# A change to a kernel

A Trainium2 kernel in Tile. Each change is traced through the code before it is run; then its result is given, and at the end why.

## The inputs

From the reference program:

~~~python
kernel_name = 'mk_macaron_d1_jaxref_r4_f4f024'
~~~

The reference program's inputs, by name, type and shape:

~~~text
L0_attn_x: float32 [4, 2048, 256]
L0_attn_ln1_w: float32 [256]
L0_attn_qw: float32 [256, 256]
L0_attn_kw: float32 [256, 256]
L0_attn_vw: float32 [256, 256]
L0_attn_bw: float32 [256, 8]
L0_attn_aw: float32 [256, 8]
L0_attn_A_log: float32 [8]
L0_attn_dt_bias: float32 [8]
L0_attn_gw: float32 [256, 256]
L0_attn_onorm_w: float32 [32]
L0_attn_ow: float32 [256, 256]
L0_attn_ln2_w: float32 [256]
L0_attn_fcw: float32 [256, 1024]
L0_attn_pw: float32 [1024, 256]
L0_ffn_router_w: float32 [8, 256]
L0_ffn_wg: float32 [8, 256, 1024]
L0_ffn_wu: float32 [8, 256, 1024]
L0_ffn_wd: float32 [8, 1024, 256]
~~~

## The kernel

This version passes the check below. Parts that the changes do not touch are left out, as marked.

~~~python
from contextlib import ExitStack
import numpy as np
import concourse.bass as bass
import concourse.tile as tile
from concourse import mybir
from concourse._compat import with_exitstack
F32 = mybir.dt.float32
BF16 = mybir.dt.bfloat16
I32 = mybir.dt.int32
AF = mybir.ActivationFunctionType
ALU = mybir.AluOpType
AX = mybir.AxisListType
PSUM = bass.MemoryType.PSUM
DRAM = bass.MemoryType.DRAM
P = 128
B = 4
C = 32
GC = 4
D = 256
H = 8
HD = 32
E = 8
FF = 1024
LN_EPS = 1e-5
RMS_EPS = 1e-6
RSQRT_MAGIC = float(0x5F3759DF)
_COLS = {}
_W = 0
for _n, _w in (
    ("ident", P), ("blk", P), ("after", P), ("upto", P), ("prior", P), ("mle", C), ("eye", C), ("rev8", E),
    ("before", P), ("iota", P), ("below", C),
):
    _COLS[_n] = (_W, _W + _w)
    _W += _w
_KEPT = _COLS["before"][0]
_PLACE = _W
_PLACES = 64
_FIND = _W + 4 * _PLACES
_STEPS = 60
_FINDS = 2 * P + E + _STEPS
def constants():
    p = np.arange(P)
    b, t = p // C, p % C
    same = b[:, None] == b[None, :]
    c = {
        "ident": np.eye(P),
        "blk": same,
        "before": same & (t[:, None] < t[None, :]),
# ... lines 49 to 66 left out
    steps = [k << b for b in range(28, -1, -2) for k in range(4)]
    find = (
        p[:, None] // k == p[None, :] // k, p[:, None] < p[None, :], p[:, None] == k * np.arange(E),
        np.broadcast_to(np.array(steps, np.int32).view(np.float32), (P, _STEPS)),
    )
    out[:, _FIND:] = np.concatenate(find, axis=1)
    return out
def bc(ap, axes, shape):
    for a in axes:
        ap = ap.unsqueeze(a)
    return ap.to_broadcast(list(shape))
@with_exitstack
def macaron_kernel(
    ctx: ExitStack,
    tc: tile.TileContext,
    x, ln1_w, qw, kw, vw, bw, aw, A_log, dt_bias, gw, onorm_w, ow, ln2_w, fcw, pw,
    router_w, wg, wu, wd, consts, out,
):
    nc = tc.nc
    T = x.shape[1]
    NCH = T // C
    NG = NCH // GC
    N = B * T
    CAP = max(1, int(1.25 * N / E))
    NT = -(-CAP // P)
    HC = NCH // 2
    assert NT * P == CAP and NCH == _PLACES
    xf, outf = (a.rearrange("b t d -> (b t) d") for a in (x, out))
    cpool = ctx.enter_context(tc.tile_pool(name="consts", bufs=1))
    dram = ctx.enter_context(tc.tile_pool(name="scratch", bufs=1, space=DRAM))
    cst = cpool.tile([P, _KEPT], F32, name="cst")
    nc.sync.dma_start(out=cst, in_=consts[:, :_KEPT])
    K = {n: cst[:, lo:hi] for n, (lo, hi) in _COLS.items() if hi <= _KEPT}
    ident = K["ident"]
    before16 = cpool.tile([P, P], BF16, name="before16")
    blk16 = cpool.tile([P, P], BF16, name="blk16")
    iota16 = cpool.tile([P, P], BF16, name="iota16")
    ident16 = cpool.tile([P, P], BF16, name="ident16")
    below16 = cpool.tile([P, C], BF16, name="below16")
    with tc.tile_pool(name="cst_b", bufs=1) as bp:
        brief = bp.tile([P, _W - _KEPT], F32, name="cst_b")
# ... lines 108 to 110 left out
        nc.vector.tensor_copy(blk16, K["blk"])
        nc.vector.tensor_copy(ident16, K["ident"])
    rw = cpool.tile([P, 2, E], F32, name="rw")
    with tc.tile_pool(name="rwp", bufs=1) as rp, tc.tile_pool(name="rwps", bufs=1, space=PSUM) as rps:
        rw_raw = rp.tile([E, D], F32, name="rw_raw")
        nc.sync.dma_start(out=rw_raw, in_=router_w)
        rwt = rps.tile([P, 2, E], F32, name="rwt")
        for k in range(2):
            nc.tensor.transpose(rwt[:, k, :], rw_raw[:, k * P : (k + 1) * P], ident[:E, :E])
        nc.vector.tensor_copy(rw, rwt)
    def rsqrt(pool, y, a, n, tag):
        half = pool.tile([P, n], F32, tag=f"rsq_h{tag}", name="rsq_h")
        w = pool.tile([P, n], F32, tag=f"rsq_w{tag}", name="rsq_w")
        nc.vector.tensor_scalar(y.bitcast(I32), a.bitcast(I32), -0.5, RSQRT_MAGIC, ALU.mult, ALU.add)
        nc.vector.tensor_scalar(half, a, -0.5, None, ALU.mult)
        for _ in range(3):
            nc.vector.tensor_tensor(w, y, y, ALU.mult)
            nc.vector.tensor_tensor(w, w, half, ALU.mult)
            nc.vector.scalar_tensor_tensor(y, w, 1.5, y, ALU.add, ALU.mult)
    def load_group(xt, g, rows):
        for b in range(B):
            r0 = b * T + g * GC * C
            nc.sync.dma_start(
                out=xt[b * C : (b + 1) * C, :, :],
                in_=rows[r0 : r0 + GC * C, :].rearrange("(c t) d -> t c d", t=C),
            )
    def store_group(rows, xt, g):
        for b in range(B):
            r0 = b * T + g * GC * C
            nc.sync.dma_start(
                out=rows[r0 : r0 + GC * C, :].rearrange("(c t) d -> t c d", t=C),
                in_=xt[b * C : (b + 1) * C, :, :],
            )
    def top2(pool, logits, W):
        n = logits.shape[1]
        TE = [P, n, E]
        def t(shape, name):
            return pool.tile(shape, F32, tag=f"t2_{name}", name=name)
# ... lines 149 to 157 left out
        for k in range(2):
# ... lines 159 to 164 left out
            if k == 0:
                nc.vector.scalar_tensor_tensor(pr, ohk, -2.0, pr, ALU.mult, ALU.add)
            oh.append(ohk)
            mk.append(mxk)
        den = t([P, n], "den")
        nc.vector.tensor_tensor(den, mk[0], mk[1], ALU.add)
# ... lines 171 to 176 left out
    def first_norm(brief, W, xn_d):
        MC = 8
        xc, nc_ = (a.rearrange("(p c) d -> p c d", p=P) for a in (xf, xn_d))
        logits = brief.tile([P, NCH, E], F32, name="logits")
        with tc.tile_pool(name="in", bufs=3) as ip, tc.tile_pool(name="in_t", bufs=3, space=PSUM) as tps, tc.tile_pool(
            name="in_l", bufs=2, space=PSUM
        ) as lps:
            some = [MC // 2] * 2
            c0 = 0
            for IC in some + [MC] * ((NCH - 2 * MC) // MC) + some:
                xt = ip.tile([P, MC, D], F32, name="xt_in")[:, :IC, :]
                nc.sync.dma_start(out=xt, in_=xc[:, c0 : c0 + IC, :])
                st = ip.tile([P, MC, 6], F32, name="in_st")
                mv = ip.tile([P, MC, 2], F32, name="in_mv")[:, :IC, :]
# ... lines 191 to 193 left out
                ve = ip.tile([P, MC], F32, name="in_ve")[:, :IC]
                nc.vector.tensor_scalar(ve, mv[:, :, 1], LN_EPS, None, ALU.add)
                r = ip.tile([P, MC], F32, name="in_r")[:, :IC]
                rsqrt(ip, r, ve, IC, "in")
                nm = ip.tile([P, MC], F32, name="in_nm")[:, :IC]
                nc.vector.scalar_tensor_tensor(nm, mv[:, :, 0], -1.0, r, ALU.mult, ALU.mult)
                xn = ip.tile([P, MC, D], F32, name="in_xn")[:, :IC, :]
                for c in range(IC):
                    if c % 2:
                        nc.scalar.activation(
                            xn[:, c, :], xt[:, c, :], AF.Identity, scale=r[:, c : c + 1], bias=nm[:, c : c + 1]
                        )
                    else:
                        nc.vector.tensor_scalar(
                            xn[:, c, :], xt[:, c, :], mv[:, c, 0:1], r[:, c : c + 1], ALU.subtract, ALU.mult
                        )
                nc.sync.dma_start(out=nc_[:, c0 : c0 + IC, :], in_=xn)
                pl = lps.tile([P, MC, E], F32, name="pl_in")[:, :IC, :]
                for c in range(0, IC, 2):
                    tp = tps.tile([P, 2, 2, P], F32, name="tp_in")
                    for i in range(2):
                        for k in range(2):
                            nc.tensor.transpose(tp[:, i, k, :], xn[:, c + i, k * P : (k + 1) * P], ident)
                    xnT = ip.tile([P, 2, 2, P], F32, name="in_xnT")
                    nc.scalar.copy(xnT, tp)
                    for i in range(2):
                        for k in range(2):
                            nc.tensor.matmul(
                                pl[:, c + i, :], xnT[:, i, k, :], rw[:, k, :], start=(k == 0), stop=(k == 1)
                            )
                nc.scalar.copy(logits[:, c0 : c0 + IC, :], pl)
                c0 += IC
                if c0 % (2 * MC) == 0:
# ... lines 227 to 229 left out
    def load_expert(wp, e):
        wg_e = wp.tile([P, 2, FF], F32, name="wg_e")
        wu_e = wp.tile([P, 2, FF], F32, name="wu_e")
        wd_e = wp.tile([P, FF // P, D], F32, name="wd_e")
        behind(nc.sync.dma_start(out=wg_e, in_=wg[e].rearrange("(k p) f -> p k f", p=P)))
        behind(nc.sync.dma_start(out=wu_e, in_=wu[e].rearrange("(k p) f -> p k f", p=P)))
        behind(nc.sync.dma_start(out=wd_e, in_=wd[e].rearrange("(k p) d -> p k d", p=P)))
        return wg_e, wu_e, wd_e
    def route(brief, m, W, wp, ready):
        aM = brief.tile([P, E, NCH], BF16, name=f"aM_{m}")
        bM = brief.tile([P, E, NCH], BF16, name=f"bM_{m}")
        wM = [brief.tile([P, E, NCH], BF16, name=f"wM{k}_{m}") for k in range(3)]
        assert NCH <= 256
        ET = [P, E, NCH]
        by_row = m == 1
        with tc.tile_pool(name=f"route{m}", bufs=1) as rp, tc.tile_pool(
            name=f"route_b{m}", bufs=2
        ) as rb, tc.tile_pool(name=f"route_ps{m}", bufs=1, space=PSUM) as ps, tc.tile_pool(
            name=f"route_pb{m}", bufs=2, space=PSUM
        ) as psb:
            find = rp.tile([P, _FINDS], F32, name="find")
            nc.sync.dma_start(out=find, in_=consts[:, _FIND:])
            expert16 = rp.tile([P, P], BF16, name="expert16")
            nc.vector.tensor_copy(expert16, find[:, :P])
            ahead16 = rp.tile([P, P], BF16, name="ahead16")
            nc.vector.tensor_copy(ahead16, find[:, P : 2 * P])
            first = find[:, 2 * P : 2 * P + E]
            steps = find[:, 2 * P + E :].bitcast(I32)
            ones16 = rp.tile([P, P], BF16, name="ones16")
            nc.vector.memset(ones16, 1.0)
            on = rp.tile([P, 2, E, NCH], F32, name="on")
            nc.gpsimd.memset(on, 1.0)
            nc.gpsimd.memset(on[:, :, :, 0:1], 0.0)
            rest = W
            for k in range(3):
                nc.scalar.copy(wM[k], rest)
                if k < 2:
                    less = rp.tile(ET, F32, name=f"less{k}")
# ... lines 268 to 270 left out
            WL = rp.tile([P, N // 16], F32, name="WL")
            nc.sync.dma_start(out=WL, in_=wl_d.rearrange("e (k p) c -> (e k) (p c)", k=P // E))
            ready.extend(load_expert(wp, e) for e in range(2))
            if by_row:
                for c in range(0, N, N // 8):
                    behind(nc.sync.dma_start(out=x1_d[c : c + N // 8, :], in_=xf[c : c + N // 8, :]))
            tl = rp.tile([P, 1], I32, name="tl")
            nc.vector.memset(tl, 0)
            for n in range(_STEPS // 4):
                cand = rb.tile([P, 4], I32, tag="cand", name="cand")
# ... lines 281 to 283 left out
                cnt = rb.tile([P, 3], F32, tag="cnt", name="cnt")
                for k in range(3):
                    over = rb.tile([P, N // 16], BF16, tag="over", name="over")
# ... lines 287 to 290 left out
                cnt16 = rb.tile([P, 3], BF16, tag="cnt16", name="cnt16")
                nc.vector.tensor_scalar(cnt16, cnt, -256.0, None, ALU.add)
                pc = psb.tile([P, 3], F32, tag="pc", name="pc")
                nc.tensor.matmul(pc, expert16, cnt16, start=True, stop=True)
                nc.vector.scalar_tensor_tensor(
                    cand[:, 1:].bitcast(F32), pc, float(CAP - 256 * P // E), cand[:, 1:].bitcast(F32),
                    ALU.is_ge, ALU.mult,
                )
                tl = rb.tile([P, 1], I32, tag="tl", name="tl")
                nc.vector.tensor_reduce(tl.bitcast(F32), cand.bitcast(F32), AX.X, ALU.max)
            PE3 = [P, 3, E]
            t3 = rp.tile(PE3, BF16, name="t3")
            tf = [rp.tile([P, E], F32, name=f"tf{k}") for k in range(2)]
# ... lines 304 to 308 left out
            p3 = psb.tile(PE3, F32, tag="pc", name="p3")
            nc.tensor.matmul(
                p3.rearrange("p k e -> p (k e)"), ones16, t3.rearrange("p k e -> p (k e)"), start=True, stop=True
            )
            thr = rp.tile([P, E], F32, name="thr")
            nc.vector.tensor_reduce(thr, p3.rearrange("p k e -> p e k"), AX.X, ALU.add)
            above = rp.tile(ET, F32, name="above")
            equal = rp.tile(ET, BF16, name="equal")
            upto = rp.tile([P, 2, E, NCH], F32, name="upto")
            eq_c = rp.tile(ET, F32, name="eq_c")
# ... lines 319 to 321 left out
            if by_row:
                nc.scalar.copy(eq_c, equal)
            else:
                pt = psb.tile(ET, F32, tag="pc", name="pt")
                nc.tensor.matmul(pt.rearrange(flat), blk16, equal.rearrange(flat), start=True, stop=True)
                nc.scalar.copy(eq_c, pt)
            nc.vector.tensor_tensor(above, W, thr_b, ALU.is_gt)
            if not by_row:
                pe = psb.tile(ET, F32, tag="pc", name="pe")
                nc.tensor.matmul(pe.rearrange(flat), before16, equal.rearrange(flat), start=True, stop=True)
            for k, x_ in enumerate((above, eq_c)):
                nc.vector.tensor_tensor_scan(
# ... lines 334 to 336 left out
            last16 = rp.tile([P, E], BF16, name="last16")
            nc.vector.tensor_copy(last16, upto[:, 0, :, NCH - 1])
            last_e = rp.tile([P, E], BF16, name="last_e")
            last = rp.tile([P, E], F32, name="last")
            po = ps.tile(PE3, F32, name="po")
            nc.tensor.matmul(po[:, 0, :], ahead16, last16, start=True, stop=True)
            nc.tensor.matmul(po[:, 1, :], ones16, last16, start=True, stop=True)
            if by_row:
                nc.vector.tensor_copy(last_e, upto[:, 1, :, NCH - 1])
                nc.tensor.matmul(po[:, 2, :], ahead16, last_e, start=True, stop=True)
            else:
                nc.vector.tensor_copy(last, upto[:, 1, :, NCH - 1])
                nc.tensor.matmul(po[:, 2, :], K["prior"], last, start=True, stop=True)
            nc.vector.tensor_tensor(eq_c, upto[:, 1], eq_c, ALU.subtract)
            if not by_row:
                nc.vector.tensor_tensor(eq_c, eq_c, pe, ALU.add)
            off = rp.tile(PE3, F32, name="off")
            nc.vector.tensor_copy(off, po)
            more = rp.tile([P, E], F32, name="more")
            nc.vector.scalar_tensor_tensor(more, off[:, 1], -float(CAP), off[:, 2], ALU.add, ALU.add)
            nc.vector.tensor_tensor(eq_c, eq_c, bc(more, [2], ET), ALU.add)
            kept = rp.tile(ET, F32, name="kept")
            nc.vector.scalar_tensor_tensor(kept, eq_c, 0.0, equal, ALU.is_lt, ALU.mult)
            nc.vector.scalar_tensor_tensor(kept, eq_c, float(CAP + 1), kept, ALU.add, ALU.mult)
            pm = rp.tile(ET, F32, name="pm")
# ... lines 362 to 364 left out
            pmi = rp.tile(ET, I32, name="pmi")
            nc.vector.tensor_scalar(pmi, pm, -1.0, None, ALU.add)
            ai = rp.tile(ET, I32, name="ai")
            nc.vector.tensor_scalar(ai, pmi, P - 1, None, ALU.bitwise_and)
            nc.vector.tensor_copy(aM, ai)
            bi = rp.tile(ET, I32, name="bi")
# ... lines 371 to 373 left out
    def places(rp, m):
        lo = _PLACE + 2 * (m - 1) * NCH
        place = rp.tile([P, 2 * NCH], F32, name="place")
        nc.sync.dma_start(out=place, in_=consts[:, lo : lo + 2 * NCH])
        place16 = rp.tile([P, 2, NCH], BF16, name="place16")
        nc.vector.tensor_copy(place16.rearrange("p a c -> p (a c)"), place)
        return place16
    def experts(m, wp, ready, place16, aM, bM, wM, xn_d, acc):
        with tc.tile_pool(name=f"ex{m}", bufs=2) as ep, tc.tile_pool(name=f"ex_g{m}", bufs=4) as gp, tc.tile_pool(
            name=f"ex_ps{m}", bufs=2, space=PSUM
        ) as ps, tc.tile_pool(name=f"ex_p1{m}", bufs=1, space=PSUM) as ps1:
            for e in range(E):
                wg_e, wu_e, wd_e = ready[e] if e < len(ready) else load_expert(wp, e)
                bb = ep.tile([P, NCH, 5, NT], BF16, name="bb")
                SH = [P, NCH, NT]
                one = ep.tile(SH, BF16, name="one")
                nc.vector.tensor_tensor(
                    one, bc(bM[:, e, :], [2], SH), bc(iota16[:, :NT], [1], SH), ALU.is_equal
                )
                for k, of in enumerate((place16[:, 0], place16[:, 1], *(w[:, e, :] for w in wM))):
                    nc.vector.tensor_tensor(bb[:, :, k, :], one, bc(of, [2], SH), ALU.mult)
                pi = ps1.tile([P, 5, NT], F32, name="pi")
                for hf in range(NCH // HC):
                    oa = ep.tile([P, HC, P], BF16, name="oa")
                    nc.vector.tensor_tensor(
                        oa, bc(aM[:, e, hf * HC : (hf + 1) * HC], [2], [P, HC, P]),
                        bc(iota16, [1], [P, HC, P]), ALU.is_equal,
                    )
                    for c in range(HC):
                        cc = hf * HC + c
                        nc.tensor.matmul(pi, oa[:, c, :], bb[:, cc, :, :], start=(cc == 0), stop=(cc == NCH - 1))
                pis = ep.tile([P, 5, NT], F32, name="pis")
                nc.vector.tensor_copy(pis, pi)
                idx = ep.tile([P, NT], I32, name="idx")
                nc.vector.scalar_tensor_tensor(idx, pis[:, 0, :], float(P), pis[:, 1, :], ALU.mult, ALU.add)
                ws = ep.tile([P, NT], F32, name="ws")
                nc.vector.tensor_tensor(ws, pis[:, 3, :], pis[:, 4, :], ALU.add)
                nc.vector.tensor_tensor(ws, ws, pis[:, 2, :], ALU.add)
                xT = ep.tile([P, 2, CAP], F32, name="xT")
                for t in range(NT):
                    xg = gp.tile([P, D], F32, name="xg")
                    nc.gpsimd.indirect_dma_start(
                        out=xg, out_offset=None, in_=xn_d[:],
                        in_offset=bass.IndirectOffsetOnAxis(ap=idx[:, t : t + 1], axis=0),
                    )
                    tp = ps1.tile([P, 2, P], F32, name="tpx")
                    for k in range(2):
                        nc.tensor.transpose(tp[:, k, :], xg[:, k * P : (k + 1) * P], ident)
                    nc.vector.tensor_copy(xT[:, :, t * P : (t + 1) * P], tp)
                for t0 in range(0, NT, 4):
                    nt = min(4, NT - t0)
                    n = nt * P
                    cols = slice(t0 * P, t0 * P + n)
                    hT = ep.tile([P, FF // P, 4 * P], F32, name="hT")
                    for f in range(FF // P):
                        fs = slice(f * P, (f + 1) * P)
                        pg = ps.tile([P, 4 * P], F32, name="pg")
                        pu = ps.tile([P, 4 * P], F32, name="pu")
                        for k in range(2):
                            nc.tensor.matmul(pg[:, :n], wg_e[:, k, fs], xT[:, k, cols], start=(k == 0), stop=(k == 1))
                        for k in range(2):
                            nc.tensor.matmul(pu[:, :n], wu_e[:, k, fs], xT[:, k, cols], start=(k == 0), stop=(k == 1))
                        sg = ep.tile([P, 4 * P], F32, name="sg")
                        nc.scalar.activation(sg[:, :n], pg[:, :n], AF.Silu)
                        nc.vector.tensor_tensor(hT[:, f, :n], sg[:, :n], pu[:, :n], ALU.mult)
                    for t in range(t0, t0 + nt):
                        po = ps.tile([P, D], F32, name="po")
                        for f in range(FF // P):
                            nc.tensor.matmul(
                                po, hT[:, f, (t - t0) * P : (t - t0 + 1) * P], wd_e[:, f, :],
                                start=(f == 0), stop=(f == FF // P - 1),
                            )
                        eo = gp.tile([P, D], F32, name="eo")
                        nc.scalar.activation(eo, po, AF.Identity, scale=ws[:, t : t + 1])
                        nc.gpsimd.indirect_dma_start(
                            out=acc[:], out_offset=bass.IndirectOffsetOnAxis(ap=idx[:, t : t + 1], axis=0),
                            in_=eo, in_offset=None, compute_op=ALU.add,
                        )
    def attention(x1_d, logits, xn_d, x2_d):
        GH = GC * H
        CH = [P, GC, H]
        CHI = [P, GC, H, C]
        HF = C // 2
        with ExitStack() as st:
            def pool(name, bufs, **kw):
                return st.enter_context(tc.tile_pool(name=f"at_{name}", bufs=bufs, **kw))
            wp, p1, p2, p3, p4 = pool("w", 1), pool("1", 1), pool("2", 2), pool("3", 3), pool("4", 4)
            p5, p6 = pool("5", 5), pool("6", 6)
            pv = pool("v", 12)
            pj = pool("pj", 2, space=PSUM)
            tpp = pool("tp", 2, space=PSUM)
            mp = pool("m", 2, space=PSUM)
            chp = pool("ch", 2, space=PSUM)
            wk = wp.tile([P, 2, 4 * D], F32, name="wk")
# ... lines 468 to 471 left out
            wba = wp.tile([P, 2, 2 * H], F32, name="wba")
            for j, w in enumerate((bw, aw)):
                nc.sync.dma_start(out=wba[:, :, j * H : (j + 1) * H], in_=w.rearrange("(k p) f -> p k f", p=P))
            wo = wp.tile([P, 2, D], F32, name="wo")
            nc.sync.dma_start(out=wo, in_=ow.rearrange("(k p) f -> p k f", p=P))
            wf = wp.tile([P, 2, FF], F32, name="wf")
            nc.sync.dma_start(out=wf, in_=fcw.rearrange("(k p) f -> p k f", p=P))
            wpj = wp.tile([P, FF // P, D], F32, name="wpj")
            nc.sync.dma_start(out=wpj, in_=pw.rearrange("(k p) d -> p k d", p=P))
            n1 = wp.tile([P, 2], F32, name="n1")
            n2 = wp.tile([P, 2], F32, name="n2")
# ... lines 483 to 485 left out
            on = wp.tile([P, 1], F32, name="on")
# ... lines 487 to 493 left out
            nA = wp.tile([P, H], F32, name="nA")
# ... lines 495 to 497 left out
            dtb = wp.tile([P, H], F32, name="dtb")
            nc.sync.dma_start(out=dtb, in_=dt_bias.partition_broadcast(P))
            def by_sequence(out, lhsT, rhs, first):
                for b in range(B):
                    q = slice(b * C, (b + 1) * C)
                    nc.tensor.matmul(
                        out[q], lhsT[q], rhs[q], start=first, stop=True, skip_group_check=True
                    )
            def newton(p, y, a, n, tag):
                w = p.tile([P, n], F32, tag=f"nw_{tag}", name="nw")
                nc.vector.tensor_scalar(y.bitcast(I32), a.bitcast(I32), -0.5, RSQRT_MAGIC, ALU.mult, ALU.add)
                for half, add in ((-3 / 16, 9 / 16), (64 / 9, -10 / 3)):
                    nc.vector.scalar_tensor_tensor(w, y, half, y, ALU.mult, ALU.mult)
                    nc.vector.tensor_tensor(w, w, a, ALU.mult)
                    nc.vector.scalar_tensor_tensor(w if add < 0 else y, w, add, w if add < 0 else y, ALU.add, ALU.mult)
                nc.vector.scalar_tensor_tensor(y, w, 5.0, y, ALU.add, ALU.mult)
            def stats(xt, c, mv):
                sx = p4.tile([P, 6], F32, tag="ln_st", name="ln_st")
                nc.vector.bn_stats(sx, xt[:, c, :])
                nc.vector.bn_aggr(mv[:, c, :], sx)
            def transposed(src, dst):
                tp = tpp.tile([P, 2, P], F32, tag="tp", name="tp")
                for k in range(2):
                    nc.tensor.transpose(tp[:, k, :], src[:, k * P : (k + 1) * P], ident)
                with urgent():
                    nc.scalar.copy(dst, tp)
            def urgent():
                return tc.high_priority(offset=2000)
            def first():
                return tc.high_priority(offset=1000)
            live = {}
            def stage_load(g):
                G = live[g] = {}
                xt = G["xt"] = p5.tile([P, GC, D], F32, tag="xt", name="xt")
                load_group(xt, g, x1_d)
                mv = G["mv"] = p6.tile([P, GC, 2], F32, tag="mv", name="mv")
                yield 0, 6
# ... lines 535 to 537 left out
                vv = p5.tile([P, 2, GC], F32, tag="vv", name="vv")
                r = G["r"] = p6.tile([P, 2, GC], F32, tag="r", name="r")
# ... lines 540 to 542 left out
                nm = G["nm"] = p6.tile([P, GC], F32, tag="nm", name="nm")
                nc.vector.scalar_tensor_tensor(nm, mv[:, :, 0], -1.0, r[:, 0, :], ALU.mult, ALU.mult)
                yield 0, 0.4, False, 1.8
            def stage_proj(g):
                G = live[g]
                xt, mv, r = G["xt"], G["mv"], G["r"]
                kq = G["kq"] = p2.tile([P, GC, 2, H, HD], F32, tag="kq", name="kq")
                ba = G["ba"] = p2.tile([P, GC, 2, H], F32, tag="ba", name="ba")
                vg = G["vg"] = []
                yield 0, 0.2
                for c in range(GC):
                    hh = p3.tile([P, D], F32, tag="hh", name="hh")
# ... lines 555 to 558 left out
                    hT = p3.tile([P, 2, P], F32, tag="hT", name="hT")
                    transposed(hh, hT)
                    yield 0.25, 0.7
                    vg.append(pv.tile([P, 2, H, HD], F32, tag="vg", name="vg"))
                    for j, dst in ((0, kq[:, c]), (1, vg[c])):
                        pp = pj.tile([P, 2 * D], F32, tag="pj", name="pp")
                        for k in range(2):
                            nc.tensor.matmul(
                                pp, hT[:, k, :], wk[:, k, j * 2 * D : (j + 1) * 2 * D],
                                start=(k == 0), stop=(k == 1),
# ... lines 569 to 573 left out
                    pb = tpp.tile([P, 2 * H], F32, tag="tp", name="pb")
                    for k in range(2):
                        nc.tensor.matmul(pb, hT[:, k, :], wba[:, k, :], start=(k == 0), stop=(k == 1))
                    nc.scalar.copy(ba[:, c].rearrange("p a h -> p (a h)"), pb)
                    yield 0.4, 0
            def stage_prep(g):
                G = live[g]
                kq, ba = G["kq"], G["ba"]
                be = p2.tile(CH, F32, tag="be", name="be")
                nc.scalar.activation(be, ba[:, :, 0, :], AF.Exp, scale=-1.0)
                za = p1.tile(CH, F32, tag="za", name="za")
                ea = p1.tile(CH, F32, tag="ea", name="ea")
# ... lines 586 to 593 left out
                with first():
                    sa = p1.tile(CH, F32, tag="sa", name="sa")
# ... lines 596 to 599 left out
                with first():
                    s2 = p1.tile(CH, F32, tag="s2", name="s2")
                    nc.vector.tensor_tensor(s2, sa, sa, ALU.mult)
                    qa = p1.tile(CH, F32, tag="qa", name="qa")
# ... lines 604 to 609 left out
                with first():
# ... lines 611 to 613 left out
                    gg = p1.tile(CH, F32, tag="gg", name="gg")
                    nc.vector.tensor_tensor(gg, za, bc(nA, [1], CH), ALU.mult)
                yield 0, 0.2, False, 1.4, True
                gm = p1.tile(CHI, F32, tag="gm", name="gm")
                for c in range(GC):
                    nc.gpsimd.tensor_tensor(gm[:, c], bc(gg[:, c], [2], [P, H, C]), bc(K["mle"], [1], [P, H, C]), ALU.mult)
                ss = p1.tile([P, GC, 2, H], F32, tag="ss", name="ss")
                for c in range(GC):
                    sq = p3.tile([P, 2, H, C], F32, tag="kqT", name="sq")
# ... lines 623 to 628 left out
                pe = tpp.tile([P, 2, GH], F32, tag="tp", name="pe")
                ggf = gg.rearrange("p c h -> p (c h)")
                nc.tensor.matmul(pe[:, 0, :], K["upto"], ggf, start=True, stop=True)
                nc.tensor.matmul(pe[:, 1, :], K["blk"], ggf, start=True, stop=True)
                eG = p2.tile([P, 2, GC, H], F32, tag="eG", name="eG")
                nc.scalar.activation(eG.rearrange("p a c h -> p a (c h)"), pe, AF.Exp)
                ed = p1.tile([P, GH, C], F32, tag="ed", name="ed")
                for i in range(2):
                    hs = slice(i * GH // 2, (i + 1) * GH // 2)
                    pd = mp.tile([P, GH // 2, C], F32, tag="m", name="pd")
                    nc.tensor.matmul(
                        pd.rearrange("p a i -> p (a i)"), K["after"],
                        gm.rearrange("p c h i -> p (c h) i")[:, hs].rearrange("p a i -> p (a i)"),
                        start=True, stop=False,
                    )
                    nc.tensor.matmul(pd, ident16, bc(below16, [1], [P, GH // 2, C]), start=False, stop=True)
                    nc.scalar.activation(ed[:, hs], pd, AF.Exp)
                    yield 1.1, 0.2
                nc.vector.tensor_scalar(ss, ss, RMS_EPS, None, ALU.add)
                rk = G["rk"] = p4.tile([P, GC, 2, H], F32, tag="rk", name="rk")
# ... lines 649 to 652 left out
                for c in range(GC):
                    hs = slice(c * H, (c + 1) * H)
                    nc.gpsimd.tensor_tensor(ed[:, hs], ed[:, hs], bc(be[:, c], [2], [P, H, C]), ALU.mult)
                yield 0, 0.8, False, 2.0, True
                KP = G["KP"] = p2.tile([P, GC, H, 2, C], F32, tag="KP", name="KP")
                WQD = G["WQD"] = p2.tile([P, GC, H, 3, C], F32, tag="WQD", name="WQD")
                A = p1.tile([P, GC, H, C], F32, tag="A", name="A")
# ... lines 660 to 662 left out
                for c in range(GC + 1):
                    if c < GC:
                        kqT.append(p3.tile([P, 2, H, C], F32, tag="kqT", name="kqT"))
# ... lines 666 to 674 left out
                    pg = mp.tile([P, H, 2, C], F32, tag="m", name="pgk")
# ... lines 676 to 684 left out
                X = p1.tile([P, C * C], F32, tag="gm", name="X")
# ... lines 686 to 703 left out
                for j in range(1, C - 1):
                    n = C - 1 - j
                    tm = p1.tile([P, C * C // 4], F32, tag="tm", name="tm")
# ... lines 707 to 719 left out
                XT = G["XT"] = p2.tile([P, GC, H, C], F32, tag="XT", name="XT")
# ... lines 721 to 725 left out
                for c in range(GC):
                    pW = mp.tile([P, H, C], F32, tag="m", name="pW")
# ... lines 728 to 732 left out
            def stage_chain(g):
                G = live[g]
                vg, XT, WQD, KP = (G[n] for n in ("vg", "XT", "WQD", "KP"))
                HH = H // 2
                xt, r, nm = (G[n] for n in ("xt", "r", "nm"))
                O = p1.tile([P, GC, H, HD], F32, tag="O", name="O")
                os_ = p1.tile([P, GC, H], F32, tag="os", name="os_")
                for c in range(GC):
                    pc = [chp.tile([P, HH, 3, C], F32, tag="ch", name="pc") for _ in range(2)]
# ... lines 742 to 747 left out
                    for f in range(2):
                        for i in range(HH):
                            by_sequence(pc[f][:, i], live["S", f][:, i, :], WQD[:, c, f * HH + i], False)
                        Z.append(p2.tile([P, HH, C], F32, tag=f"Z{f}", name="Z"))
# ... lines 752 to 754 left out
                    for f in range(2):
                        for i in range(HH):
                            by_sequence(pc[f][:, i, 1:], Z[f][:, i, :], KP[:, c, f * HH + i], False)
                        OS = p2.tile([P, HH, 2, C], F32, tag=f"S{f}", name="OS")
                        with urgent():
                            nc.vector.transpose(OS, pc[f][:, :, 1:])
                        live["S", f] = OS[:, :, 1]
                        out_c.append(OS[:, :, 0])
                        yield 0.5, 0.15, True, 0.5, True
                    so = p2.tile([P, H, HD], F32, tag="so", name="so")
# ... lines 765 to 771 left out
                ro = p2.tile(CH, F32, tag="ro", name="ro")
# ... lines 773 to 778 left out
                x1 = G["x1"] = p2.tile([P, GC, D], F32, tag="x1", name="x1")
                sx = G["sx"] = p2.tile([P, GC], F32, tag="sx", name="sx")
                for c in range(GC):
# ... lines 782 to 784 left out
                    oT = p3.tile([P, 2, P], F32, tag="hT", name="oT")
# ... lines 786 to 790 left out
                    pp = tpp.tile([P, D], F32, tag="tp", name="ppo")
                    for k in range(2):
                        nc.tensor.matmul(pp, oT[:, k, :], wo[:, k, :], start=(k == 0), stop=(k == 1))
                    with urgent():
                        nc.vector.scalar_tensor_tensor(x1[:, c, :], pp, 0.5, x1[:, c, :], ALU.mult, ALU.add)
                    junk = p2.tile([P, D], F32, tag="so", name="junk")
                    nc.scalar.activation(junk, x1[:, c, :], AF.Square, accum_out=sx[:, c : c + 1])
                    yield 0.86, 0.2, False, 0.42, True
            def stage_out(g):
                G = live[g]
                xt, x1, sx = (G[n] for n in ("xt", "x1", "sx"))
                nc.vector.tensor_scalar(sx, sx, 1.0 / D, RMS_EPS, ALU.mult, ALU.add)
                rx = p2.tile([P, GC], F32, tag="rx", name="rx")
                newton(p2, rx, sx, GC, "x")
                for c in range(GC):
                    nc.gpsimd.tensor_tensor(xt[:, c, :], xt[:, c, :], x1[:, c, :], ALU.add)
                yield 0, 1.2, False, 1.8
                mv = p2.tile([P, GC, 2], F32, tag="mv2", name="mv2")
                for c0 in range(0, GC, 2):
                    hT2 = p2.tile([P, 2, 2 * P], F32, tag="hT2", name="hT2")
                    for i in range(2):
                        c = c0 + i
                        hh = p3.tile([P, D], F32, tag="hh", name="hh2")
# ... lines 814 to 817 left out
                    mT = p1.tile([P, FF // P, 2 * P], F32, tag="mT", name="mT")
                    for f in range(0, FF // P, 2):
                        pm_ = pj.tile([P, 2, 2 * P], F32, tag="pj", name="pm_")
                        for i in range(2):
                            for k in range(2):
                                nc.tensor.matmul(
                                    pm_[:, i, :], wf[:, k, (f + i) * P : (f + i + 1) * P], hT2[:, k, :],
                                    start=(k == 0), stop=(k == 1),
# ... lines 826 to 830 left out
                    for i in range(2):
                        c = c0 + i
                        py = pj.tile([P, D], F32, tag="pj", name="py")
                        for f in range(FF // P):
                            nc.tensor.matmul(
                                py, mT[:, f, i * P : (i + 1) * P], wpj[:, f, :],
                                start=(f == 0), stop=(f == FF // P - 1),
                            )
                            if f % 2 == 1 and f < FF // P - 1:
                                yield 0.86, 0
                        with urgent():
# ... lines 842 to 845 left out
                ve = p2.tile([P, GC], F32, tag="ve", name="ve")
                nc.vector.tensor_scalar(ve, mv[:, :, 1], LN_EPS, None, ALU.add)
                r3 = p2.tile([P, GC], F32, tag="r3", name="r3")
                newton(p2, r3, ve, GC, "r")
                nm3 = p2.tile([P, GC], F32, tag="nm3", name="nm3")
                nc.vector.scalar_tensor_tensor(nm3, mv[:, :, 0], -1.0, r3, ALU.mult, ALU.mult)
                yield 0, 0.5, False, 1.6
                xn = p1.tile([P, GC, D], F32, tag="xn", name="xn")
                for c in range(GC):
# ... lines 855 to 858 left out
                    xnT = p3.tile([P, 2, P], F32, tag="hT", name="xnT")
                    transposed(xn[:, c, :], xnT)
                    yield 0.25, 0.7
                    pl = tpp.tile([P, E], F32, tag="tp", name="pl")
                    for k in range(2):
                        nc.tensor.matmul(pl, xnT[:, k, :], rw[:, k, :], start=(k == 0), stop=(k == 1))
                    nc.scalar.copy(logits[:, g * GC + c, :], pl)
                    yield 0.4, 0.3
                store_group(xn_d, xn, g)
                del live[g]
            plans = {}
            def weave(stages, period):
                now = since = 0.0
                small = False
                last = len(stages) - 1
                taken = set()
                def vector(t, work, urgent):
                    n, k = round(10 * work), round(10 * t)
                    while n > 0:
# ... lines 878 to 889 left out
                while done[last] < NG - 1:
                    for i, (begin, n, stage, held) in enumerate(stages):
                        g = done[i] + 1
                        if todo[i] or g == NG or (i and done[i - 1] < g):
                            continue
                        if all(done[j] >= g - b for j, b in held):
                            known = plans.get(stage)
                            todo[i] = [now, 0.0, n, stage(g), known, plans.setdefault(stage, []), 0]
                    ready = [i for i, t in enumerate(todo) if t and t[0] <= now]
                    if not ready:
                        now = min(t[0] for t in todo if t)
                        continue
                    turn = small if now - since < (1.6 if small else 2.4) else not small
                    def rank(i):
                        t = todo[i]
                        coming = t[4][t[6]] if t[4] and t[6] < len(t[4]) else (0, 0, False)
                        due = (done[i] + 1 + stages[i][0]) * period + t[1]
                        return bool(coming[0]) and 1 + (coming[2] != turn), due
                    i = min(ready, key=rank)
                    t = todo[i]
                    step = next(t[3], None)
                    if step is None:
                        todo[i] = None
                        done[i] += 1
                        continue
                    pe, wait, is_small, work, urgent = (*step, *(False, 0, False)[len(step) - 2 :])
                    step = (pe, wait + work, is_small)
                    if t[4] is None:
                        t[5].append(step)
                    t[6] += 1
                    if step[0] and is_small != small:
                        small, since = not small, now
                        now += 0.2
                    now += step[0]
                    begin = now if step[0] else t[0]
                    end = vector(begin, work, urgent)
                    t[0] = (begin if urgent is None else end) + wait
                    total = sum(x[0] + x[1] for x in t[4]) if t[4] else t[2]
                    t[1] += (step[0] + step[1]) / total * t[2]
            for f in range(2):
                live["S", f] = p2.tile([P, H // 2, 2, C], F32, tag=f"S{f}", name="S0")[:, :, 1]
# ... lines 931 to 937 left out
            )
            with tc.manual_schedule(engines={mybir.EngineType.PE}):
                weave(stages, 78)
    keep = ctx.enter_context(tc.tile_pool(name="keep", bufs=1))
    xn1 = dram.tile([N, D], F32, name="xn1")
    xn2 = dram.tile([N, D], F32, name="xn2")
    x1_d = dram.tile([N, D], F32, name="x1_d")
    wl_d = dram.tile([E, P, NCH], F32, name="wl_d")
    with tc.tile_pool(name="brief1", bufs=1) as brief:
        W = brief.tile([P, E, NCH], F32, name="W1")
        first_norm(brief, W, xn1)
        with tc.tile_pool(name="ex_w1", bufs=2) as wp, tc.tile_pool(name="place1", bufs=1) as rp:
            ready, place16 = [], places(rp, 1)
            found = route(brief, 1, W, wp, ready)
            experts(1, wp, ready, place16, *found, xn1, x1_d)
    logits2 = keep.tile([P, NCH, E], F32, name="logits2")
    attention(x1_d, logits2, xn2, outf)
    with tc.tile_pool(name="brief2", bufs=1) as brief:
        W = brief.tile([P, E, NCH], F32, name="W2")
        with tc.tile_pool(name="top2", bufs=1) as pool:
            top2(pool, logits2, W)
        with tc.tile_pool(name="ex_w2", bufs=2) as wp, tc.tile_pool(name="place2", bufs=1) as rp:
            ready, place16 = [], places(rp, 2)
            found = route(brief, 2, W, wp, ready)
            experts(2, wp, ready, place16, *found, xn2, outf)
_INS = [
    "L0_attn_x", "L0_attn_ln1_w", "L0_attn_qw", "L0_attn_kw", "L0_attn_vw", "L0_attn_bw", "L0_attn_aw",
    "L0_attn_A_log", "L0_attn_dt_bias", "L0_attn_gw", "L0_attn_onorm_w", "L0_attn_ow", "L0_attn_ln2_w",
    "L0_attn_fcw", "L0_attn_pw", "L0_ffn_router_w", "L0_ffn_wg", "L0_ffn_wu", "L0_ffn_wd",
]
def kernel(**inputs):
# ... lines 969 to 973 left out
    for name, a in given:
        a = np.ascontiguousarray(a)
        arrays[f"in_{name}_dram"] = a
        args.append(
            nc.dram_tensor(f"in_{name}_dram", a.shape, mybir.dt.from_np(a.dtype), kind="ExternalInput").ap()
        )
    shape = tuple(inputs["L0_attn_x"].shape)
    out = nc.dram_tensor("out_0_dram", shape, F32, kind="ExternalOutput").ap()
# ... lines 982 to 986 left out
~~~

## The check

Each version is built for the chip and then run in the instruction-level simulator with its race detector on. The run must end, and the outputs must be finite and agree with the reference within bounds. A version can fail by a data race, a semaphore race, a deadlock, NaN or inf, wrong values, a read of memory that it has not written, or a refusal by the build. The simulator fills memory that was never written with NaN and refuses most reads of bytes that still belong to an earlier tile. Tile gives a tile its slot at its first write; tiles of one tag take their slots in the order in which the code first writes them, while other ready work may be reordered; a deadlock over slots is found when the kernel is built.

## Change 1, to the kernel above

~~~diff
--- before.py
+++ after.py
@@ -89,7 +89,7 @@
     N = B * T
     CAP = max(1, int(1.25 * N / E))
     NT = -(-CAP // P)
-    HC = NCH // 2
+    HC = NCH // 4
     assert NT * P == CAP and NCH == _PLACES
     xf, outf = (a.rearrange("b t d -> (b t) d") for a in (x, out))
     cpool = ctx.enter_context(tc.tile_pool(name="consts", bufs=1))
@@ -382,8 +382,8 @@
         with tc.tile_pool(name=f"ex{m}", bufs=2) as ep, tc.tile_pool(name=f"ex_g{m}", bufs=4) as gp, tc.tile_pool(
             name=f"ex_ps{m}", bufs=2, space=PSUM
         ) as ps, tc.tile_pool(name=f"ex_p1{m}", bufs=1, space=PSUM) as ps1:
-            for e in range(E):
-                wg_e, wu_e, wd_e = ready[e] if e < len(ready) else load_expert(wp, e)
+            slots = {}
+            def one_hot(e):
                 bb = ep.tile([P, NCH, 5, NT], BF16, name="bb")
                 SH = [P, NCH, NT]
                 one = ep.tile(SH, BF16, name="one")
@@ -392,16 +392,22 @@
                 )
                 for k, of in enumerate((place16[:, 0], place16[:, 1], *(w[:, e, :] for w in wM))):
                     nc.vector.tensor_tensor(bb[:, :, k, :], one, bc(of, [2], SH), ALU.mult)
-                pi = ps1.tile([P, 5, NT], F32, name="pi")
+                parts = []
                 for hf in range(NCH // HC):
-                    oa = ep.tile([P, HC, P], BF16, name="oa")
+                    oa = ep.tile([P, HC, P], BF16, name="oa", bufs=4)
                     nc.vector.tensor_tensor(
                         oa, bc(aM[:, e, hf * HC : (hf + 1) * HC], [2], [P, HC, P]),
                         bc(iota16, [1], [P, HC, P]), ALU.is_equal,
                     )
-                    for c in range(HC):
-                        cc = hf * HC + c
-                        nc.tensor.matmul(pi, oa[:, c, :], bb[:, cc, :, :], start=(cc == 0), stop=(cc == NCH - 1))
+                    parts.append(oa)
+                slots[e] = bb, parts
+            def find(e):
+                bb, parts = slots[e]
+                pi = ps1.tile([P, 5, NT], F32, name="pi")
+                for c in range(NCH):
+                    nc.tensor.matmul(
+                        pi, parts[c // HC][:, c % HC, :], bb[:, c, :, :], start=(c == 0), stop=(c == NCH - 1)
+                    )
                 pis = ep.tile([P, 5, NT], F32, name="pis")
                 nc.vector.tensor_copy(pis, pi)
                 idx = ep.tile([P, NT], I32, name="idx")
@@ -410,16 +416,29 @@
                 nc.vector.tensor_tensor(ws, pis[:, 3, :], pis[:, 4, :], ALU.add)
                 nc.vector.tensor_tensor(ws, ws, pis[:, 2, :], ALU.add)
                 xT = ep.tile([P, 2, CAP], F32, name="xT")
-                for t in range(NT):
-                    xg = gp.tile([P, D], F32, name="xg")
-                    nc.gpsimd.indirect_dma_start(
-                        out=xg, out_offset=None, in_=xn_d[:],
-                        in_offset=bass.IndirectOffsetOnAxis(ap=idx[:, t : t + 1], axis=0),
-                    )
-                    tp = ps1.tile([P, 2, P], F32, name="tpx")
-                    for k in range(2):
-                        nc.tensor.transpose(tp[:, k, :], xg[:, k * P : (k + 1) * P], ident)
-                    nc.vector.tensor_copy(xT[:, :, t * P : (t + 1) * P], tp)
+                slots[e] = idx, ws, xT
+            def gather(e, t):
+                idx, ws, xT = slots[e]
+                xg = gp.tile([P, D], F32, name="xg")
+                nc.gpsimd.indirect_dma_start(
+                    out=xg, out_offset=None, in_=xn_d[:],
+                    in_offset=bass.IndirectOffsetOnAxis(ap=idx[:, t : t + 1], axis=0),
+                )
+                tp = ps1.tile([P, 2, P], F32, name="tpx")
+                for k in range(2):
+                    nc.tensor.transpose(tp[:, k, :], xg[:, k * P : (k + 1) * P], ident)
+                nc.scalar.copy(xT[:, :, t * P : (t + 1) * P], tp)
+            one_hot(0)
+            find(0)
+            for t in range(4):
+                gather(0, t)
+            for e in range(E):
+                wg_e, wu_e, wd_e = ready[e] if e < len(ready) else load_expert(wp, e)
+                idx, ws, xT = slots[e]
+                more = {(0, i): (0, 4 + i) for i in range(NT - 4)} if e == 0 else {}
+                if e + 1 < E:
+                    more |= {(1, 2 + i): (e + 1, i) for i in range(6)}
+                    more |= {(2, 2 * i): (e + 1, 6 + i) for i in range(NT - 6)}
                 for t0 in range(0, NT, 4):
                     nt = min(4, NT - t0)
                     n = nt * P
@@ -436,6 +455,10 @@
                         sg = ep.tile([P, 4 * P], F32, name="sg")
                         nc.scalar.activation(sg[:, :n], pg[:, :n], AF.Silu)
                         nc.vector.tensor_tensor(hT[:, f, :n], sg[:, :n], pu[:, :n], ALU.mult)
+                        if (t0 // 4, f) in more:
+                            gather(*more[t0 // 4, f])
+                    if t0 == 0 and e + 1 < E:
+                        one_hot(e + 1)
                     for t in range(t0, t0 + nt):
                         po = ps.tile([P, D], F32, name="po")
                         for f in range(FF // P):
@@ -449,6 +472,8 @@
                             out=acc[:], out_offset=bass.IndirectOffsetOnAxis(ap=idx[:, t : t + 1], axis=0),
                             in_=eo, in_offset=None, compute_op=ALU.add,
                         )
+                    if t0 == 0 and e + 1 < E:
+                        find(e + 1)
     def attention(x1_d, logits, xn_d, x2_d):
         GH = GC * H
         CH = [P, GC, H]
@@ -949,7 +974,8 @@
         with tc.tile_pool(name="ex_w1", bufs=2) as wp, tc.tile_pool(name="place1", bufs=1) as rp:
             ready, place16 = [], places(rp, 1)
             found = route(brief, 1, W, wp, ready)
-            experts(1, wp, ready, place16, *found, xn1, x1_d)
+            with tc.manual_schedule(engines={mybir.EngineType.PE}):
+                experts(1, wp, ready, place16, *found, xn1, x1_d)
     logits2 = keep.tile([P, NCH, E], F32, name="logits2")
     attention(x1_d, logits2, xn2, outf)
     with tc.tile_pool(name="brief2", bufs=1) as brief:
@@ -959,7 +985,8 @@
         with tc.tile_pool(name="ex_w2", bufs=2) as wp, tc.tile_pool(name="place2", bufs=1) as rp:
             ready, place16 = [], places(rp, 2)
             found = route(brief, 2, W, wp, ready)
-            experts(2, wp, ready, place16, *found, xn2, outf)
+            with tc.manual_schedule(engines={mybir.EngineType.PE}):
+                experts(2, wp, ready, place16, *found, xn2, outf)
 _INS = [
     "L0_attn_x", "L0_attn_ln1_w", "L0_attn_qw", "L0_attn_kw", "L0_attn_vw", "L0_attn_bw", "L0_attn_aw",
     "L0_attn_A_log", "L0_attn_dt_bias", "L0_attn_gw", "L0_attn_onorm_w", "L0_attn_ow", "L0_attn_ln2_w",
~~~

### Trace

1. The hunks, in order.
- `HC` goes from `NCH // 2` to `NCH // 4`: shape of `oa`, number of parts.
- The expert loop head becomes `slots = {}` and `one_hot(e)`: tags `bb`, `one`.
- `oa` gets `bufs=4`; the `pi` matmuls move to `find(e)`, one loop over `parts[c // HC]`.
- `gather(e, t)` is split out (tags `xg`, `tpx`, `xT`); the evacuation moves from `nc.vector.tensor_copy` to `nc.scalar.copy`; a prologue and the table `more` are added.
- Gathers are issued inside the `f` loop; `one_hot(e + 1)` follows the `f` loop of `t0 == 0`.
- `find(e + 1)` follows the `po` loop of `t0 == 0`.
- Both `experts` calls go under `tc.manual_schedule(engines={PE})`.

2. Constants. `NCH == _PLACES` gives 64, so T = 2048, N = 8192, CAP = int(1.25 · 8192 / 8) = 1280, NT = 10, HC = 16. The `t0` loop runs 0, 4, 8 with `nt` = 4, 4, 2; `t0 // 4` is 0, 1, 2; `f` runs 0 to 7.

3. Does `find` read the same operands? `parts[c // HC][:, c % HC, :]` at c = 0 is part 0 row 0; at c = 37 part 2 row 5, made from `aM` column 2·16 + 5 = 37; at c = 63 part 3 row 15. The flags `start=(c == 0)`, `stop=(c == NCH - 1)` span one group. `pi` is alone in its tile, so no other `start=True` falls in its bank.

4. Is every column of `xT` gathered before it is read, for expert 0? The prologue writes t = 0..3, columns 0:512, which block 0 reads. `more` holds (0, 0)..(0, 5) → t = 4..9, all issued in block 0. Block 1 reads columns 512:1024 (t = 4..7), block 2 reads 1024:1280 (t = 8, 9). All ten precede their readers in program order.

5. For expert e + 1? Keys (1, 2)..(1, 7) give t = 0..5. Keys (2, 0), (2, 2), (2, 4), (2, 6) give t = 6..9. Every key has f ≤ 7 and is reached, since the `f` loop has 8 trips even when `nt` = 2. The keys of blocks 0, 1 and 2 do not collide. At e = 7 `more` is empty, and its `xT` was filled during e = 6.

6. Does `slots` hold the right tuple at each use? `one_hot(e + 1)` stores `(bb, parts)`; `find(e + 1)` replaces it by `(idx, ws, xT)` at the end of block 0. The first `gather(e + 1, 0)` is at (1, 2), after that. The block 0 gathers of expert 0 read `slots[0]`. The loop's own `idx, ws, xT` are bound once per expert, and `gather` binds locals only. The scatter of expert e therefore uses its own `idx` and `ws`.

7. Slots of `oa`. Four parts are alive until `find` reads them, and `bufs=4` gives four. The first part of e + 1 needs the slot of part 0 of e, whose readers are in `find(e)`, issued one expert earlier. No wait points forward. The printed code shows no other `bufs=` on a `tile()` call, so its acceptance by the builder cannot be read off the page and stays a risk.

8. Slots with two buffers. `bb`, `one`, `pis`: the tile of e + 1 takes the slot of e − 1, long released. `idx` and `ws` of e + 1 are written in block 0 of e, while those of e are alive; the slot of e − 1 was last read by scatters and `eo` activations of e − 1, earlier in program order. `xT` of e + 1 is first written at (1, 2) of e and takes the slot of e − 1, last read in block 2 of e − 1. Two live tiles at most, in each tag.

9. PSUM. `ps` has `pg`, `pu`, `po` at two banks each, 6 banks; `ps1` has `pi` (200 bytes) and `tpx` (1024 bytes), one bank each. The total is 8 of 8, unchanged. `tpx` has one slot: the transposes of gather t + 1 wait for the `scalar.copy` of gather t, which waits only on earlier transposes. ScalarE may read PSUM and write SBUF in fp32, and the destination keeps partitions in dim 0. The copy is the only reader of that bank, so the two-engine collision described in the Trainium skill, "PSUM — Partial Sum Buffer", has no second party; `pg` and `po` are in other banks.

10. Can the fixed PE order close a cycle? PE order in block 1 of e: `pg`, `pu` for f, then two transposes. These wait on `xg`, whose DMA waits on `idx` of e + 1, which waits on `pi`, earlier on PE. The neighbours of the new copy on ScalarE are the `Silu` of f and of f + 1; both depend on matmuls that need no later copy. `xg` has 4 slots, each freed by transposes in gather order, which is also first-write order. On the GpSimd queue, gathers may be issued early; one for t + 4 waits on the transposes of t. Those lie behind `po` matmuls on PE, which need `eo` slots freed by scatters on the same queue. For e + 1, gather 4 needs the transposes at (1, 2), behind four `po` groups of block 0. Their four `eo` tiles need the scatters of e − 1 done, which are older in program order and ready before `idx` of e + 1 exists. A tile gets its slot only when one is free, so gather 4 is not queued ahead of them. For expert 0 in block 0 no `eo` is pending. No cycle forms.

11. Weights. `load_expert(wp, e)` for e ≥ 2 stays at the loop head with two buffers; it takes the slot of e − 2, whose matmuls all precede. The definition of `behind` is left out. Its calls in `load_expert` for e ≥ 2 now run inside the manual schedule, which names PE only, while they wrap SP DMAs.

12. DRAM. The gathers read `xn_d` (`xn1`, `xn2`), which nothing in `experts` writes; the scatters add into `acc` (`x1_d`, `outf`), a different tensor. The Trainium skill, "DMA: Bandwidth & Descriptors", warns that accumulating DMAs lose writes unless one waits for the other. Each scatter names all of `acc[:]` as output, so Tile tracks them as writes to one range, and their program order is unchanged. No removed block carried a wait: dependencies follow the tiles.

13. SBUF. `oa` was 2 × 32 × 128 × 2 = 16384 bytes and is 4 × 16 × 128 × 2 = 16384 bytes. No other tag changes shape or count.

14. Weighing. No step found an unwritten column, a wrong index, a third live tile in a two-slot tag or a forward wait. The riskiest new access is the write of `xT` for e + 1 during the matmuls of e; it is closed by `bufs=2` on `ep` and by `find(e + 1)` standing at the end of block 0, before key (1, 2). The residual risks are a slot deadlock at build under the fixed PE order and a refusal of `bufs=4`. The forecast is a pass.

Verdict before the run: it passes the check (chance of passing: 85 in 100).

### Result

The version passed the check. It also gave the right result on a Trainium2 chip.

## Why change 1 passed

A near version read memory that it had not written, or went out of bounds:

~~~text
RuntimeError: Attempt to read data for sbuf tensor xT_1536 (id: 340) accessed memory that's uninitialized
~~~

From that version to this one:

~~~diff
--- before.py
+++ after.py
@@ -436,8 +436,8 @@
                 wg_e, wu_e, wd_e = ready[e] if e < len(ready) else load_expert(wp, e)
                 idx, ws, xT = slots[e]
-                more = {(0, 2 * i): (0, 4 + i) for i in range(NT - 4)} if e == 0 else {}
+                more = {(0, i): (0, 4 + i) for i in range(NT - 4)} if e == 0 else {}
                 if e + 1 < E:
-                    more |= {(1, 4 + 2 * i): (e + 1, i) for i in range(6)}
-                    more |= {(2, 4 * i): (e + 1, 6 + i) for i in range(NT - 6)}
+                    more |= {(1, 2 + i): (e + 1, i) for i in range(6)}
+                    more |= {(2, 2 * i): (e + 1, 6 + i) for i in range(NT - 6)}
                 for t0 in range(0, NT, 4):
                     nt = min(4, NT - t0)
~~~

The fragile place is the table `more`, which must issue every remaining `gather` before `xT[:, k, cols]` is read. The rule comes from the code: a remaining gather runs only under `if (t0 // 4, f) in more:`, with `t0 // 4` in 0..2 and `f` in `range(FF // P)`, 0..7. A key with a larger `f` is skipped silently.

Here all keys fit: `(0, i)` gives f = 0..5 for t = 4..9; `(1, 2 + i)` gives f = 2..7 for t = 0..5; `(2, 2 * i)` gives f = 0, 2, 4, 6 for t = 6..9. `(1, 7)` leaves no margin.

In the near version `(0, 2 * i)` reaches f = 8 and 10, so t = 8 and 9 of expert 0, columns 1024:1280, are never written. `(1, 4 + 2 * i)` drops t = 2..5 and `(2, 4 * i)` drops t = 8, 9 of later experts. The message reports an uninitialized read of `xT_1536` without naming expert or instruction; likely it is the first `pg` matmul of expert 0 at `t0` = 8, the earliest such read in program order. The near version on a chip: not run.

The trace in hindsight. Steps 4 and 5 decided it: they listed every key of `more` against the 8 trips of `f` and found all ten gathers per expert ahead of their readers, which is where the near version broke. Step 9 is wrong to say that the bank of `tpx` has no second party: the TensorE transposes that write it are one, and they stay apart from `nc.scalar.copy` only because Tile orders the two engines. Its words that the copy waits only on earlier transposes also miss the first copy into a new `xT`, which needs the slot named in step 8. Step 10 is wrong for key `(1, 7)`, where the next ScalarE instruction in program order is an `eo` activation, not a `Silu`. None of these changes the forecast. The result settles the two open doubts: the build accepts `bufs=4` on `tile()` and finds no slot deadlock under the fixed PE order. Step 11 rested on `behind`, whose definition is left out. Step 10 rested on a guess about how Tile queues gathers against scatters on GpSimd, and step 12 on Tile ordering the scatters through `acc[:]`; the race detector's pass supports that in the simulator.

To carry over. When work is moved into a loop through a lookup table keyed by loop indices, list every key against the loop's real range and confirm that each slice of the destination tile is written before its first reader, since a key outside the range is skipped without an error.
